# A change to a kernel

A Trainium2 kernel in raw Bass. Each change is traced through the code before it is run; then its result is given, and at the end why.

## The inputs

From the reference program:

~~~python
kernel_name = 'mk_adj_ffn_d1_adj_r2_5c47db'
~~~

The reference program's inputs, by name, type and shape:

~~~text
x: float32 [2048, 256]
adj: int32 [2048, 2048]
nodemask: int32 [2048]
L0_gnn_h_target: float32 [2048, 256]
L0_gnn_ln1_scale: float32 [256]
L0_gnn_ln1_bias: float32 [256]
L0_gnn_Wq: float32 [256, 256]
L0_gnn_bq: float32 [256]
L0_gnn_Wk: float32 [256, 256]
L0_gnn_bk: float32 [256]
L0_gnn_Wv: float32 [256, 256]
L0_gnn_bv: float32 [256]
L0_gnn_Wo: float32 [256, 256]
L0_gnn_bo: float32 [256]
L0_gnn_ln2_scale: float32 [256]
L0_gnn_ln2_bias: float32 [256]
L0_gnn_W1: float32 [256, 1024]
L0_gnn_W2: float32 [1024, 256]
L0_ffn_gate_w: float32 [8, 256]
L0_ffn_w1: float32 [8, 1024, 256]
L0_ffn_b1: float32 [8, 1024]
L0_ffn_w2: float32 [8, 256, 1024]
L0_ffn_b2: float32 [8, 256]
~~~

## The kernel

This version passes the check below. Parts that the changes do not touch are left out, as marked.

~~~python
from contextlib import ExitStack
import concourse.bass as bass
from concourse import mybir
ALU = mybir.AluOpType
ACT = mybir.ActivationFunctionType
AX = mybir.AxisListType
F32 = mybir.dt.float32
F32R = mybir.dt.float32r
BF16 = mybir.dt.bfloat16
F16 = mybir.dt.float16
I32 = mybir.dt.int32
U32 = mybir.dt.uint32
P = 128
EPS = 1e-5
NO_EDGE = -(2.0**100)
WSCALE = 64.0
def at_least(eng, sem, value):
    if not isinstance(value, int) or value > 0:
        eng.wait_ge(sem, value)
def graph_attention_and_experts(nc, x, adj, adjT, nodemask, h_target, ln1_scale, ln1_bias, Wq, bq, Wk, bk, Wv, bv,
                                Wo, bo, ln2_scale, ln2_bias, W1, W2, gate_wT, w1T, b1, w2T, b2, out, stop=9):
    T, D = x.shape
    NT = T // P
    DC = D // P
    H = 8
    HD = D // H
# ... lines 27 to 29 left out
    GT = 4
    NG = NT // GT
    QSCALE = float(HD) ** -0.5
    KR = 3 * HD
    F = W1.shape[1]
    FC = F // P
    E, _, HE = w1T.shape
    HC = HE // P
    ctx = ExitStack()
    with ctx:
        def sem(name):
            return ctx.enter_context(nc.semaphore(name))
# ... lines 42 to 51 left out
        ps = ctx.enter_context(nc.psum_tensor("ps", [P, 8, 512], F32))
        ident = sb("ident", [P, P], F32)
        identb = sb("identb", [P, P], BF16)
        m01 = sb("m01", [P, NT], F32)
        minus_half = sb("minus_half", [P, NT], F32)
# ... lines 57 to 64 left out
        ctx.enter_context(ph12)
        v_all = sb("v_all", [P, NT, H, 2, HD], F32, ph12)
        x_in = sem("x_in")
        h_in = sem("h_in")
        small_in = sem("small_in")
        w_in = sem("w_in")
        stat_step = sem("stat_step")
# ... lines 72 to 77 stand in the diff
        hs_ready = sem("hs_ready")
        ht_ready = sem("ht_ready")
        tr_ready = sem("tr_ready")
        tr_copied = sem("tr_copied")
        kq_ready = sem("kq_ready")
        kq_high = sem("kq_high")
        kq_split = sem("kq_split")
        v_ready = sem("v_ready")
        v_ones = sem("v_ones")
        v_stored = sem("v_stored")
        kq_out = [sem("kq_out0"), sem("kq_out1")]
        ht_out = sem("ht_out")
        wq_scaled = sem("wq_scaled")
        pool_step = sem("pool_step")
        with ph1:
            def s1(name, shape, dt):
                return sb(name, shape, dt, ph1)
            xs = s1("xs", [P, NT, D], F32)
            hh = s1("hh", [P, NT, D], F32)
            sT = s1("sT", [P, 2, DC, GT * P], F32)
            kq_hi = s1("kq_hi", [P, 2, 512], F32R)
            kq_lo = s1("kq_lo", [P, 2, 512], F32R)
            wqkv = s1("wqkv", [P, 3, DC, D], F32)
            ln_s = s1("ln_s", [P, D], F32)
            ln_b = s1("ln_b", [P, D], F32)
            bv_b = s1("bv_b", [P, D], F32)
            bkq = s1("bkq", [P, 2, DC], F32)
            nm_i = s1("nm_i", [P, NT], I32)
            stats = s1("stats", [P, 3, NT, 6], F32)
            mean = s1("mean", [P, 3, NT], F32)
            var = s1("var", [P, 3, NT], F32)
            rstd = s1("rstd", [P, 3, NT], F32)
            tmp = s1("tmp", [P, 4, NT], F32)
            block = nc.Block()
            with block:
                @block.sync
                def _(sp):
                    sp.dma_start(xs[:, :, :], x.rearrange("(i p) d -> p i d", p=P)).then_inc(x_in, 16)
                    sp.dma_start(hh[:, :, :], h_target.rearrange("(i p) d -> p i d", p=P)).then_inc(h_in, 16)
                    sp.dma_start(ln_s[:, :], ln1_scale.partition_broadcast(P)).then_inc(small_in, 16)
                    sp.dma_start(ln_b[:, :], ln1_bias.partition_broadcast(P)).then_inc(small_in, 16)
                    sp.dma_start(nm_i[:, :], nodemask.rearrange("(i p) -> p i", p=P),
                                 allow_slow_non_contiguous=True).then_inc(small_in, 16)
                    sp.dma_start(bv_b[:, :], bv.partition_broadcast(P)).then_inc(small_in, 16)
                    for n, w in enumerate((Wk, Wq, Wv)):
                        sp.dma_start(wqkv[:, n, :, :], w.rearrange("(c p) n -> p c n", p=P)).then_inc(w_in, 16)
                    for n, w in enumerate((bk, bq)):
                        sp.dma_start(bkq[:, n, :], w.rearrange("(c p) -> p c", p=P),
                                     allow_slow_non_contiguous=True).then_inc(w_in, 16)
                    for n, stack in enumerate((k_stack, q_stack)):
                        with sp.Fori(0, NG) as g:
                            for c in range(DC):
                                sp.wait_ge(kq_split, n * NG * DC + DC * g + c + 1)
                                for r, part in enumerate((kq_hi, kq_lo, kq_hi) if n == 0 else (kq_hi, kq_hi, kq_lo)):
                                    sp.dma_start(stack[4 * c:4 * c + 4, r, :, bass.ds(g * 512, 512)],
                                                 part[:, c, :].bitcast(F32))\
                                        .then_inc(kq_out[c], 16)
                    sp.wait_ge(ht_ready, NT)
                    sp.dma_start(ht_rows.rearrange("(i p) d -> p i d", p=P), hh[:, :, :]).then_inc(ht_out, 16)
                    sp.wait_ge(ht_out, 16)
                    for c in range(DC):
                        sp.wait_ge(kq_out[c], 2 * NG * 3 * 16)
                @block.gpsimd
                def _(pool):
                    pool.memset(minus_half[:, :], -0.5).then_inc(const_ready, 1)
                    pool.memset(v_all[:, :, :, 1, :], 1.0).then_inc(v_ones, 1)
                    pool.memset(ident[:, :], 0.0).then_inc(pool_step, 1)
                    pool.memset(identb[:, :], 0.0).then_inc(pool_step, 1)
                    pool.wait_ge(pool_step, 2)
                    for m in (ident, identb):
# ... lines 148 to 161 stand in the diff
                    def then(ins):
                        steps[0] += 1
                        ins.then_inc(stat_step, 1)
                        dve.wait_ge(stat_step, steps[0])
                    def moments(n):
                        e, o = stats[:, n, :, 1], stats[:, n, :, 4]
                        dve.tensor_tensor(tmp[:, 0, :], e, o, ALU.add)
                        dve.tensor_tensor(tmp[:, 1, :], e, o, ALU.subtract)
                        then(dve.tensor_tensor(tmp[:, 2, :], stats[:, n, :, 2], stats[:, n, :, 5], ALU.add))
                        dve.tensor_scalar(mean[:, n, :], tmp[:, 0, :], 0.5, None, ALU.mult)
                        then(dve.tensor_tensor(tmp[:, 3, :], tmp[:, 1, :], tmp[:, 1, :], ALU.mult))
# ... lines 173 to 216 stand in the diff
                            dve.wait_ge(kq_high, k + 1)
                            dve.scalar_tensor_tensor(out=kq_lo[:, c, :], in0=ps[:, 2 + c, :], scalar=bkq[:, n, c:c + 1],
                                                     in1=kq_hi[:, c, :].bitcast(F32), op0=ALU.add, op1=ALU.subtract)\
                                .then_inc(kq_split, 1)
                    with dve.Fori(0, NG) as g:
                        split_low(0, g)
                        for i in range(GT):
                            dve.wait_ge(v_ready, GT * g + i + 1)
                            dve.tensor_tensor(v_all[:, GT * g + i, :, 0, :],
# ... lines 226 to 295 stand in the diff
        UPT = T // 512
        maxima_scores = sem("maxima_scores")
        maxima_read = sem("maxima_read")
        negmax_ready = sem("negmax_ready")
        negmax_turned = sem("negmax_turned")
        shift_high = sem("shift_high")
        shift_split = sem("shift_split")
# ... lines 303 to 315 left out
        ones_ready = sem("ones_ready")
        ph2 = ExitStack()
        with ph2:
            def s2(name, shape, dt):
                return sb(name, shape, dt, ph2)
            ks = s2("ks", [KR + 2, H, T], F32R)
            qs = s2("qs", [KR + 2, 4, TB], F32R)
            maskA = s2("maskA", [P, TPB, T], BF16)
            maskB = s2("maskB", [P, 2, NT, TB], BF16)
# ... lines 325 to 340 left out
            block = nc.Block()
            with block:
                @block.sync
                def _(sp):
                    def load_q(n, b, h):
                        sp.dma_start(qs[0:KR, h % 4, :].bitcast(F32), q_rows[h, :, bass.ds(b * TB, TB)])\
# ... lines 347 to 349 left out
                    def load_adjB(b, h):
                        sp.dma_start(adjB[:, h % 2, :, :], adjT_t[:, 2 * h:2 * h + 2, bass.ds(b * TB, TB)])\
                            .then_inc(adjB_in[h % 2], 16)
                    def store_shift(n, h):
                        sp.wait_ge(shift_split, n + 1)
                        for r, rows in enumerate((shift_hi, shift_lo)):
                            sp.dma_start(qs[KR + r:KR + r + 1, h % 4, :].bitcast(F32), rows[:, h % 2, :].bitcast(F32))\
                                .then_inc(shift_rows[h % 4], 16)
                    def store_context(n, b, h):
                        wait_apart(sp, context_summed, n + 2)
                        at = bass.ds(b * TB, TB)
# ... lines 361 to 363 left out
                    sp.dma_start(ks[0:KR, 0, :].bitcast(F32), k_rows[0, :, :]).then_inc(k_in[0], 16)
                    for a in range(2):
                        load_adjA(a, a)
                    for h in range(1, 3):
                        load_q(h, 0, h)
                        sp.dma_start(ks[0:KR, h, :].bitcast(F32), k_rows[h, :, :]).then_inc(k_in[h], 16)
# ... lines 370 to 378 left out
                    for h in range(3, H):
                        sp.dma_start(ks[0:KR, h, :].bitcast(F32), k_rows[h, :, :]).then_inc(k_in[h], 16)
                    with sp.Fori(0, NB) as b:
# ... lines 382 to 395 left out
                            if h == H - 1:
                                store_context(n, b, h)
                    for i in range(2):
                        sp.wait_ge(context_out[i], 16 + 32 * NB * H // 2)
                    for i in range(4):
                        sp.wait_ge(q_in[i], 16 * (NB * H // 4 + (1 if i < 3 else 0)))
                        sp.wait_ge(shift_rows[i], 32 * (NB * H // 4 + (1 if i == 0 else 0)))
# ... lines 403 to 411 stand in the diff
                        dve.memset(credit[:, 3 + i:4 + i], 0.0).then_inc(context_out[i], 16)
                    def mask_a(b, a):
                        dve.wait_ge(adjA_in[a % 2], 16 * (b * (TPB // 2) + a // 2 + 1))
                        dve.tensor_scalar(maskA[:, a, :], adjA[:, a % 2, :], 0.0, NO_EDGE, ALU.is_equal, ALU.mult)\
                            .then_inc(maskA_ready, 1)
                    def mask_b(b, h):
                        dve.wait_ge(adjB_in[h % 2], 16 * (b * (H // 2) + h // 2 + 1))
                        dve.tensor_scalar(maskB[:, b % 2, 2 * h:2 * h + 2, :], adjB[:, h % 2, :, :], 0.0, NO_EDGE,
                                          ALU.is_equal, ALU.mult).then_inc(maskB_ready, 1)
                    def turned_shift(n, par):
# ... lines 422 to 425 left out
                        dve.tensor_tensor(shift_lo[:, par, :], turned, shift_hi[:, par, :].bitcast(F32),
                                          ALU.subtract).then_inc(shift_split, 1)
                    def add_halves(n, b, h):
                        dve.wait_ge(context_out[h % 2], 16 + 32 * (b * (H // 2) + h // 2))
                        dve.wait_ge(part_ready, n + 1)
                        dve.tensor_tensor(total[:, h % 2, :], ps[0:2 * HD, 6 + h % 2, :], part[:, :], ALU.add)\
                            .then_inc(context_summed, 1)
                    def maxima(n, par, beside):
                        for u in range(UNITS):
                            a, k = u // UPT, u % UPT
                            wait_apart(dve, maxima_scores, UNITS * n + u + 1)
                            dve.tensor_tensor_reduce(masked[:, k, :], ps[:, u % 2, :],
                                                     maskA[:, a, k * 512:(k + 1) * 512],
                                                     1.0, NO_EDGE, ALU.add, ALU.max,
# ... lines 440 to 469 left out
                    with dve.Fori(0, NB) as b:
                        for h in range(H):
                            step(b * H + h, b, h)
                @block.scalar
                def _(act):
                    def copy_half(n, h):
                        act.wait_ge(context_added, 8 * n + 10)
                        act.wait_ge(context_summed, n + 1)
                        act.activation(part[:, :], ps[2 * HD:4 * HD, 6 + h % 2, :], ACT.Copy).then_inc(part_ready, 1)
                    act.wait_ge(ones_ready, 1)
                    act.activation(credit[0:2, 5:6], ks[KR:KR + 2, 0, 0:1].bitcast(F32), ACT.Copy)\
                        .then_inc(weights_ready, 1)
                    with act.Fori(0, NB) as b:
                        for h in range(H):
                            n = b * H + h
                            for j in range(8):
                                act.wait_ge(scores_ready, 8 * n + j + 1)
                                act.wait_ge(context_added, 8 * n + j + 1)
                                act.activation(weights[:, j % 2, :, :], ps[:, 2 + 2 * (j % 2):4 + 2 * (j % 2), :],
                                               ACT.Exp).then_inc(weights_ready, 1)
                                if j == 0 and h:
                                    copy_half(n - 1, h - 1)
                            if h == H - 1:
                                copy_half(n, h)
                @block.tensor
                def _(pe):
                    def piece(n, b, h, u):
# ... lines 497 to 500 left out
                        at_least(pe, maxima_read, UNITS * n + u - 1)
                        pe.matmul(ps[:, u % 2, :], qs[0:KR, h % 4, a * P:(a + 1) * P],
                                  ks[0:KR, h, k * 512:(k + 1) * 512], start=True, stop=True)\
# ... lines 504 to 509 left out
                    def key_scores(n, b, h, j):
# ... lines 511 to 514 left out
                        at_least(pe, weights_ready, 8 * n + j)
                        for i in range(2):
                            bank = ps[:, 2 + 2 * (j % 2) + i, :]
                            pe.matmul(bank, ks[:, h, (2 * j + i) * P:(2 * j + i + 1) * P], qs[:, h % 4, :],
                                      start=True, stop=False)
                            mm = pe.matmul(bank, identb[:, :], maskB[:, b % 2, 2 * j + i, :], start=False, stop=True)
                        mm.then_inc(scores_ready, 1)
                    def add_context(n, h, j):
                        pe.wait_ge(weights_ready, 8 * n + j + 2)
                        for i in range(2):
                            mm = pe.matmul(ps[2 * i * HD:2 * (i + 1) * HD, 6 + h % 2, :],
                                           v_all[:, 2 * j + i, h, :, :].rearrange("p t d -> p (t d)"),
# ... lines 527 to 540 stand in the diff
                            n = b * H + h
                            b1_, h1 = (b, h + 1) if h + 1 < H else (b + 1, 0)
                            b2_, h2 = (b, h + 2) if h + 2 < H else (b + 1, h + 2 - H)
                            for j in range(8):
                                piece(n + 2, b2_, h2, 2 * j)
                                if j < 7:
                                    key_scores(n, b, h, j + 1)
                                else:
# ... lines 549 to 559 left out
        ROW = 272
# ... lines 561 to 588 left out
        def stage_high(act, s, n):
            act.wait_ge(wst_in[n], 16 * s + 16)
            act.activation(wall[:, s, n, 0, :], wst[:, n, :], ACT.Copy, scale=WSCALE).then_inc(wst_high[n], 1)
        def stage_low(dve, s, n):
            dve.wait_ge(wst_high[n], s + 1)
            dve.scalar_tensor_tensor(out=wall[:, s, n, 1, :], in0=wst[:, n, :], scalar=WSCALE,
                                     in1=wall[:, s, n, 0, :], op0=ALU.mult, op1=ALU.subtract)\
# ... lines 596 to 599 left out
        with ph3:
# ... lines 601 to 627 left out
            rows = s3("rows", [P, TPB, ROW], F32)
# ... lines 629 to 648 left out
            tokens = s3("tokens", [P, NT], F32)
# ... lines 650 to 702 left out
            block = nc.Block()
            with block:
                @block.sync
                def _(sp):
                    def load_inv(b):
                        for h in range(H):
                            at = h % (H // DC) * HD
                            sp.dma_start(rT[at:at + HD, h // (H // DC), :],
                                         inv_sums[h, bass.ds(b * TB, TB)].partition_broadcast(HD)).then_inc(inv_in, 16)
# ... lines 712 to 716 left out
                    def load_h(b, p):
                        sp.dma_start(htb[:, p, :, :], ht_rows[bass.ds(b * TB, TB), :]
                                     .rearrange("(a p) d -> p a d", p=P)).then_inc(h3_in[p], 16)
                    def load_x(b, p):
                        sp.dma_start(xb[:, p, :, :], x[bass.ds(b * TB, TB), :]
# ... lines 722 to 730 left out
                    for n, w in enumerate((W1, W2)):
# ... lines 732 to 738 left out
                    def load_context(b, at):
                        wait_apart(sp, attn_ready, TPB * b)
                        sp.dma_start(cT[:, :, :], ctx_cols[:, bass.ds(at * TB, TB)]
                                     .rearrange("(c p) t -> p c t", p=P)).then_inc(ctx_in, 16)
                        load_inv(at)
                    def store_x1(b, bb, p):
                        sp.wait_ge(x1_ready, TPB * (b + 1) + 1)
                        load_h((b + 2) % NB, p)
                        sp.dma_start(sum_rows[bass.ds(b * TB, TB), :].rearrange("(a p) d -> p a d", p=P),
# ... lines 748 to 752 left out
                    with sp.Fori(0, NB // 2) as bb:
# ... lines 754 to 763 left out
                    for e in range(E):
                        r = sp.value_load(counts[0:1, 0, e:e + 1], min_val=0, max_val=T)
                        sp.dma_start(expert_rows[bass.ds(r + e * REGION, P), :], pad[:, :]).then_inc(pads_out, 16)
# ... lines 767 to 773 left out
                @block.gpsimd
                def _(pool):
                    pool.memset(pad[:, :], 0.0).then_inc(c3_step, 1)
                    pool.wait_ge(c3_step, 1)
                    pool.iota(pad[:, D + E:D + E + 1], pattern=[[0, 1]], base=T, channel_multiplier=1,
                              allow_small_or_imprecise_dtypes=True).then_inc(c3_ready, 1)
                    pool.iota(tokens[:, :], pattern=[[P, NT]], base=0, channel_multiplier=1,
# ... lines 781 to 788 left out
                    pool.memset(rows[:, :, D + E:ROW], 0.0).then_inc(c3_ready, 1)
# ... lines 790 to 794 left out
                    def inverse_root(k, b):
                        pool.wait_ge(var3[k], b + 1)
                        pool.tensor_tensor(mo3[:, k, 7, :], mo3[:, k, 6, :], minus_half[:, 0:TPB], ALU.pow)\
                            .then_inc(rstd3[k], 1)
# ... lines 799 to 807 left out
                    def scale_context(b):
                        pool.wait_ge(ctx_in, 16 * b + 16)
                        pool.wait_ge(inv_in, 16 * H * (b + 1))
                        pool.tensor_tensor(cT[:, :, :], cT[:, :, :], rT[:, :, :], ALU.mult).then_inc(ctx_scaled, 1)
# ... lines 812 to 824 left out
                    pool.wait_ge(scattered, 16 * (TOPK * NT + 1))
                @block.vector
                def _(dve):
# ... lines 828 to 843 left out
                    def moments(k, mark, settle):
# ... lines 845 to 855 left out
                        dve.scalar_tensor_tensor(out=m[:, 6, :], in0=m[:, 2, :], scalar=1.0 / D, in1=m[:, 5, :],
                                                 op0=ALU.mult, op1=ALU.add).then_inc(var3[k], 1)
# ... lines 858 to 874 left out
                    def second_norm(b, p, at):
# ... lines 876 to 883 left out
                        for a in range(TPB):
                            dve.tensor_tensor(u3[:, a, :], u3[:, a, :], s2_b[:, :], ALU.mult).then_inc(h2_scaled, 1)
                        dve.wait_ge(h2_scaled, TPB * b + TPB)
                        for a in range(TPB):
                            dve.scalar_tensor_tensor(out=htb[:, p, a, :], in0=sh2_b[:, :],
                                                     scalar=m01[:, bass.ds(at + a, 1)], in1=u3[:, a, :],
                                                     op0=ALU.mult, op1=ALU.add).then_inc(h2_ready, 1)
# ... lines 891 to 918 left out
                    def expert_rows_of(b, p):
                        dve.wait_ge(rstd3[1], b + 1)
                        dve.wait_ge(scattered, 16 * TOPK * TPB * b + 16)
                        for a in range(TPB):
                            dve.tensor_scalar(rows[:, a, 0:D], xb[:, p, a, :], mo3[:, 1, 3, a:a + 1],
                                              mo3[:, 1, 7, a:a + 1], ALU.subtract, ALU.mult).then_inc(xn_ready, 1)
# ... lines 925 to 953 left out
                    def send(b):
# ... lines 955 to 968 left out
                        dve.tensor_copy(rows[:, :, D + E], tokens[:, bass.ds(b * TPB, TPB)]).then_inc(rows_ready, 1)
# ... lines 970 to 1038 left out
                    def then(ins):
                        steps[0] += 1
                        ins.then_inc(link_e, 1)
                        dve.wait_ge(link_e, steps[0])
# ... lines 1043 to 1067 left out
                def _(act):
                    def high_turned(b, p):
                        for c in range(DC):
                            act.wait_ge(h2T_ready, DC * b + c + 1)
                            act.activation(hT[:, p, 0, c, :], ps[:, 2 + c, :], ACT.Copy).then_inc(h2T_high, 1)
                    def hidden_high(b, f):
                        act.wait_ge(g_split, FC * b + f + 1)
                        act.wait_ge(up_ready, FC * b + f + 1)
                        act.activation(g32[:, f % 2, :], ps[:, f % 2, :], ACT.Gelu_apprx_tanh,
                                       scale=1.0 / WSCALE).then_inc(gelu_ready, 1)
                        act.wait_ge(gelu_ready, FC * b + f + 1)
                        act.wait_ge(down_done, FC * b + f + 1)
                        act.activation(gT[:, 0, f % 2, :], g32[:, f % 2, :], ACT.Copy).then_inc(g_high, 1)
                    def copy_xnT(b):
                        act.wait_ge(xnT_ready, b + 1)
                        act.activation(xnT[:, :, :], ps[:, 2:4, :], ACT.Copy).then_inc(xnT_copied, 1)
                    def gap_exponential(b):
                        act.wait_ge(gap_ready, b + 1)
                        act.activation(gap[:, 1, :], gap[:, 0, :], ACT.Exp).then_inc(gap_exp, 1)
                    for n in range(2):
                        stage_high(act, 0, n)
                    high_turned(0, 0)
                    with act.Fori(0, NB // 2) as bb:
                        for p in range(2):
                            b = 2 * bb + p
                            for f in range(FC):
                                hidden_high(b, f)
                                if f in (1, 3, 5):
                                    stage_high(act, *beside(p, f // 2, bb))
                                if p and f == 4:
                                    copy_xnT(b - 1)
                                if p and f == 7:
                                    gap_exponential(b - 1)
                            high_turned(b + 1, 1 - p)
                        copy_xnT(b)
                        gap_exponential(b)
                @block.tensor
                def _(pe):
                    def attention_out(b):
                        pe.wait_ge(ctx_scaled, b + 1)
                        for a in range(TPB):
                            for c in range(DC):
                                mm = pe.matmul(ps[:, 2 + a // 2, a % 2 * D:(a % 2 + 1) * D],
                                               cT[:, c, a * P:(a + 1) * P], wo[:, c, :],
                                               start=(c == 0), stop=(c == DC - 1))
                            mm.then_inc(attn_ready, 1)
                    def turn_h2(b, p):
                        pe.wait_ge(h2_ready, TPB * b + TPB)
                        for c in range(DC):
                            for a in range(TPB):
                                mm = pe.transpose(ps[:, 2 + c, a * P:(a + 1) * P], htb[:, p, a, c * P:(c + 1) * P],
                                                  ident[:, :])
                            mm.then_inc(h2T_ready, 1)
                    def hidden(b, p, f):
                        if f >= 2:
                            pe.wait_ge(gelu_ready, FC * b + f - 1)
                        for n, (w, h) in enumerate(((0, 0), (0, 1), (1, 0))):
                            for c in range(DC):
                                mm = pe.matmul(ps[:, f % 2, :], up(0, w, c, f), hT[:, p, h, c, :],
                                               start=(n == 0 and c == 0), stop=(n == 2 and c == DC - 1))
                        mm.then_inc(up_ready, 1)
                    def back(b, f):
# ... lines 1130 to 1132 left out
                        for a in range(TPB):
                            for n, (g, w) in enumerate(((0, 0), (0, 1), (1, 0))):
                                mm = pe.matmul(ps[:, 4 + a, 0:D], gT[:, g, f % 2, a * P:(a + 1) * P], down(0, w, f),
                                               start=(f == 0 and n == 0), stop=(f == FC - 1 and n == 2))
                        mm.then_inc(down_done, 1)
                    def turn_xn(b):
                        pe.wait_ge(xn_ready, TPB * b + TPB)
                        for c in range(DC):
                            for a in range(TPB):
                                mm = pe.transpose(ps[:, 2 + c, a * P:(a + 1) * P], rows[:, a, c * P:(c + 1) * P],
                                                  ident[:, :])
                        mm.then_inc(xnT_ready, 1)
                    def gates(b):
                        pe.wait_ge(xnT_copied, b + 1)
                        for a in range(TPB):
                            for c in range(DC):
                                mm = pe.matmul(ps[:, 2, a * E:(a + 1) * E], xnT[:, c, a * P:(a + 1) * P],
                                               gw[:, c, :], start=(c == 0), stop=(c == DC - 1))
                        mm.then_inc(gates_ready, 1)
                    def ranks(b):
# ... lines 1153 to 1157 left out
                        for k in range(TPB):
                            mm = pe.matmul(ps[:, 3, TPB * E:(TPB + 1) * E], onesb[:, :], member[:, k, :],
                                           start=(k == 0), stop=(k == TPB - 1))
                        mm.then_inc(rank_ready, 1)
# ... lines 1162 to 1205 left out
        with ph4:
# ... lines 1207 to 1235 left out
            block = nc.Block()
            with block:
                @block.sync
                def _(sp):
                    for q in range(2):
                        sp.dma_start(xr[:, q, :], expert_rows[bass.ds(first_row(sp, q), P), :]).then_inc(row_in[q], 16)
                    for s in LATE:
                        for n in range(2):
                            load_stage(sp, s, n)
                    with sp.Fori(0, NBLK // 2) as jj:
                        for q in range(2):
                            j = 2 * jj + q
                            sp.wait_ge(xT_ready, j + 1)
                            sp.wait_ge(meta_ready, j + 1)
                            sp.dma_start(xr[:, q, :], expert_rows[bass.ds(first_row(sp, j + 2), P), :])\
                                .then_inc(row_in[q], 16)
                    for q in range(2):
                        sp.wait_ge(added[q], 16 * (NBLK // 2 + 1))
                    sp.dma_start(out[:, :], sum_rows[0:T, :]).then_inc(out_done, 16)
                    sp.wait_ge(out_done, 16)
                    for q in range(2):
                        sp.wait_ge(row_in[q], 16 * (NBLK // 2 + 1))
                @block.gpsimd
                def _(pool):
                    for i in range(2):
                        pool.dma_start(sum_rows[T + i * (P // 2):T + (i + 1) * (P // 2), :],
                                       pad[i * (P // 2):(i + 1) * (P // 2), 0:D]).then_inc(added[i], 16)
                    with pool.Fori(0, NBLK // 2) as jj:
                        for q in range(2):
                            j = 2 * jj + q
                            pool.wait_ge(y_step, 2 * j + 2)
                            pool.wait_ge(y_ready, j + 3)
                            wait_apart(pool, added[1 - q], 16 * (jj + 1 + q))
                            pool.indirect_dma_start(
                                out=sum_rows[:, :], in_=y4[:, q, :], in_offset=None,
                                out_offset=bass.IndirectOffsetOnAxis(ap=ids[:, q, :], axis=0),
                                bounds_check=T + P - 1, compute_op=ALU.add).then_inc(added[q], 16)
                @block.vector
                def _(dve):
# ... lines 1275 to 1315 left out
                def _(act):
                    def high_rows(j, q):
                        act.wait_ge(xT_ready, j + 1)
                        act.activation(xT[:, q, 0, :], ps[:, 6 + q, 0:D], ACT.Copy).then_inc(xT_high, 1)
                    def middle(j, q):
                        e = expert(act, j)
                        for m in range(HC):
                            if m % 4 == 0:
                                act.wait_ge(mid_ready, 2 * j + m // 4 + 1)
                            act.activation(g4[:, q, m * P:(m + 1) * P],
                                           ps[:, 2 * q + m // 4, m % 4 * P:(m % 4 + 1) * P], ACT.Gelu,
                                           bias=b1s[:, e, m:m + 1], scale=1.0 / WSCALE).then_inc(mid_gelu, 1)
                        act.wait_ge(mid_gelu, HC * j + HC)
                        act.activation(gT4[:, 0, q, :], g4[:, q, :], ACT.Copy).then_inc(mid_high, 1)
                    for n in range(2):
                        stage_high(act, LATE[0], n)
                    act.wait_ge(c_in, 32)
                    for q in range(2):
                        high_rows(q, q)
                    middle(0, 0)
                    for n in range(2):
                        stage_high(act, LATE[1], n)
                    with act.Fori(0, NBLK // 2) as jj:
                        for q in range(2):
                            j = 2 * jj + q
                            high_rows(j + 2, q)
                            middle(j + 1, 1 - q)
                @block.tensor
                def _(pe):
                    def turn_rows(j, q, loads):
                        pe.wait_ge(row_in[q], loads)
                        for c in range(DC):
                            mm = pe.transpose(ps[:, 6 + q, c * P:(c + 1) * P], xr[:, q, c * P:(c + 1) * P],
                                              ident[:, :])
                        mm.then_inc(xT_ready, 1)
                    def first_half(j, q, e):
# ... lines 1352 to 1355 left out
                        for m in range(HC):
                            for c in range(DC):
                                for n, (w, x_) in enumerate(((0, 0), (0, 1), (1, 0))):
                                    mm = pe.matmul(ps[:, 2 * q + m // 4, m % 4 * P:(m % 4 + 1) * P],
                                                   up(s, w, c, m), xT[:, q, x_, c * P:(c + 1) * P],
                                                   start=(n == 0 and c == 0), stop=(n == 2 and c == DC - 1))
                            if m % 4 == 3:
                                mm.then_inc(mid_ready, 1)
                    def second_half(j, q, e):
# ... lines 1365 to 1367 left out
                        for m in range(HC):
                            for n, (g, w) in enumerate(((0, 0), (0, 1), (1, 0))):
                                mm = pe.matmul(ps[:, 4 + q, 0:D], gT4[:, g, q, m * P:(m + 1) * P], down(s, w, m),
                                               start=(m == 0 and n == 0), stop=(m == HC - 1 and n == 2))
                        mm.then_inc(end_ready, 1)
# ... lines 1373 to 1411 left out
~~~

## The check

Each version is built for the chip and then run in the instruction-level simulator with its race detector on. The run must end, and the outputs must be finite and agree with the reference within bounds. A version can fail by a data race, a semaphore race, a deadlock, NaN or inf, wrong values, a read of memory that it has not written, or a refusal by the build. The simulator fills memory that was never written with NaN and refuses most reads of bytes that still belong to an earlier tile. The race detector takes semaphore waits and drains, with what follows from them, as order. Queue order serves between TensorE's matmuls and transposes, except in the row-tile case below; on another engine it does not order a compute instruction's write after an earlier compute instruction's read, whatever the distance. It also counts as data races, when nothing orders them, two engines on one PSUM bank and 32-partition quadrant, reads included; two matmuls from different row tiles of one tiling mode into one bank and quadrant; and two Pool instructions in which different Q7 cores both read or both write the same 16 partitions, the cores being counted from each operand's start partition. A wait on an engine's compute instruction covers its earlier compute instructions. Most reads of SBUF or PSUM bytes last written under another tensor's name are refused, padding included.

## Change 1, to the kernel above

~~~diff
--- before.py
+++ after.py
@@ -72,6 +72,7 @@
         var_ready = sem("var_ready")
         rstd_ready = sem("rstd_ready")
         dve_step = sem("dve_step")
+        xn_ready1 = sem("xn_ready1")
         xn_scaled = sem("xn_scaled")
         hn_ready = sem("hn_ready")
         hn_scaled = sem("hn_scaled")
@@ -148,14 +149,20 @@
                         pool.affine_select(out=m[:, :], in_=m[:, :], compare_op=ALU.not_equal, fill=1.0, base=0,
                                            pattern=[[-1, P]], channel_multiplier=1).then_inc(const_ready, 1)
                     pool.wait_ge(const_ready, 1)
-                    for n in range(3):
-                        pool.wait_ge(var_ready, n + 1)
+                    def inverse_root(n, turn):
+                        pool.wait_ge(var_ready, turn)
                         pool.tensor_tensor(rstd[:, n, :], var[:, n, :], minus_half[:, :], ALU.pow)\
                             .then_inc(rstd_ready, 1)
+                    def scale_rows(rows, normalised, scaled):
+                        for i in range(NT):
+                            pool.wait_ge(normalised, i + 1)
+                            pool.tensor_tensor(rows[:, i, :], rows[:, i, :], ln_s[:, :], ALU.mult).then_inc(scaled, 1)
+                    inverse_root(0, 1)
+                    inverse_root(2, 2)
                     pool.wait_ge(small_in, 64)
-                    with pool.Fori(0, NT) as i:
-                        pool.wait_ge(hn_ready, i + 1)
-                        pool.tensor_tensor(hh[:, i, :], hh[:, i, :], ln_s[:, :], ALU.mult).then_inc(hn_scaled, 1)
+                    scale_rows(xs, xn_ready1, xn_scaled)
+                    inverse_root(1, 3)
+                    scale_rows(hh, hn_ready, hn_scaled)
                 @block.vector
                 def _(dve):
                     steps = [0]
@@ -173,44 +180,46 @@
                         then(dve.tensor_scalar(tmp[:, 3, :], tmp[:, 3, :], 0.25, EPS, ALU.mult, ALU.add))
                         dve.scalar_tensor_tensor(out=var[:, n, :], in0=tmp[:, 2, :], scalar=1.0 / D, in1=tmp[:, 3, :],
                                                  op0=ALU.mult, op1=ALU.add).then_inc(var_ready, 1)
-                    for n, (src, arrived) in enumerate(((xs, x_in), (hh, h_in))):
-                        dve.wait_ge(arrived, 16)
-                        with dve.Fori(0, NT) as i:
+                    def tile_stats(n, src, done):
+                        for i in range(NT):
                             dve.bn_stats(stats[:, n, i, :], src[:, i, :]).then_inc(dve_step, 1)
-                        dve.wait_ge(dve_step, NT * (n + 1))
+                        dve.wait_ge(dve_step, done)
                         moments(n)
-                        if n == 0:
-                            dve.wait_ge(small_in, 64)
-                            then(dve.tensor_scalar(m01[:, :], nm_i[:, :], 1.0, None, ALU.is_equal))
-                            dve.wait_ge(w_in, 16 * 5)
-                            dve.tensor_scalar(wqkv[:, 1, :, :], wqkv[:, 1, :, :], QSCALE, None, ALU.mult)\
-                                .then_inc(wq_scaled, 1)
-                            dve.tensor_scalar(bkq[:, 1, :], bkq[:, 1, :], QSCALE, None, ALU.mult)\
-                                .then_inc(wq_scaled, 1)
+                    def normalise(n, rows, done):
+                        for i in range(NT):
+                            dve.tensor_scalar(rows[:, i, :], rows[:, i, :], mean[:, n, i:i + 1],
+                                              rstd[:, n, i:i + 1], ALU.subtract, ALU.mult).then_inc(done, 1)
+                    def shift(rows, scaled, done):
+                        for i in range(NT):
+                            dve.wait_ge(scaled, i + 1)
+                            dve.scalar_tensor_tensor(out=rows[:, i, :], in0=ln_b[:, :], scalar=m01[:, i:i + 1],
+                                                     in1=rows[:, i, :], op0=ALU.mult, op1=ALU.add).then_inc(done, 1)
+                    dve.wait_ge(x_in, 16)
+                    tile_stats(0, xs, NT)
+                    dve.wait_ge(small_in, 64)
+                    then(dve.tensor_scalar(m01[:, :], nm_i[:, :], 1.0, None, ALU.is_equal))
                     dve.wait_ge(rstd_ready, 1)
-                    with dve.Fori(0, NT) as i:
-                        dve.tensor_scalar(xs[:, i, :], xs[:, i, :], mean[:, 0, bass.ds(i, 1)], rstd[:, 0, bass.ds(i, 1)],
+                    for i in range(NT):
+                        dve.tensor_scalar(xs[:, i, :], xs[:, i, :], mean[:, 0, i:i + 1], rstd[:, 0, i:i + 1],
                                           ALU.subtract, ALU.mult).then_inc(dve_step, 1)
-                        dve.wait_ge(dve_step, 2 * NT + 2 * i + 1)
+                        dve.wait_ge(dve_step, NT + 2 * i + 1)
                         dve.bn_stats(stats[:, 2, i, :], xs[:, i, :]).then_inc(dve_step, 1)
-                    dve.wait_ge(dve_step, 4 * NT)
+                    dve.wait_ge(dve_step, 3 * NT)
                     moments(2)
+                    dve.wait_ge(w_in, 16 * 5)
+                    dve.tensor_scalar(wqkv[:, 1, :, :], wqkv[:, 1, :, :], QSCALE, None, ALU.mult)\
+                        .then_inc(wq_scaled, 1)
+                    dve.tensor_scalar(bkq[:, 1, :], bkq[:, 1, :], QSCALE, None, ALU.mult)\
+                        .then_inc(wq_scaled, 1)
                     dve.wait_ge(rstd_ready, 2)
+                    then(dve.tensor_tensor(rstd[:, 2, :], rstd[:, 2, :], m01[:, :], ALU.mult))
+                    normalise(2, xs, xn_ready1)
+                    dve.wait_ge(h_in, 16)
+                    tile_stats(1, hh, 4 * NT)
+                    shift(xs, xn_scaled, hs_ready)
+                    dve.wait_ge(rstd_ready, 3)
                     then(dve.tensor_tensor(rstd[:, 1, :], rstd[:, 1, :], m01[:, :], ALU.mult))
-                    with dve.Fori(0, NT) as i:
-                        dve.tensor_scalar(hh[:, i, :], hh[:, i, :], mean[:, 1, bass.ds(i, 1)], rstd[:, 1, bass.ds(i, 1)],
-                                          ALU.subtract, ALU.mult).then_inc(hn_ready, 1)
-                    dve.wait_ge(rstd_ready, 3)
-                    then(dve.tensor_tensor(rstd[:, 2, :], rstd[:, 2, :], m01[:, :], ALU.mult))
-                    base = 4 * NT
-                    with dve.Fori(0, NT) as i:
-                        dve.tensor_scalar(xs[:, i, :], xs[:, i, :], mean[:, 2, bass.ds(i, 1)], rstd[:, 2, bass.ds(i, 1)],
-                                          ALU.subtract, ALU.mult).then_inc(dve_step, 1)
-                        dve.wait_ge(dve_step, base + 2 * i + 1)
-                        dve.tensor_tensor(xs[:, i, :], xs[:, i, :], ln_s[:, :], ALU.mult).then_inc(dve_step, 1)
-                        dve.wait_ge(dve_step, base + 2 * i + 2)
-                        dve.scalar_tensor_tensor(out=xs[:, i, :], in0=ln_b[:, :], scalar=m01[:, bass.ds(i, 1)],
-                                                 in1=xs[:, i, :], op0=ALU.mult, op1=ALU.add).then_inc(hs_ready, 1)
+                    normalise(1, hh, hn_ready)
                     def split_low(n, g):
                         for c in range(DC):
                             k = n * NG * DC + DC * g + c
@@ -226,70 +235,69 @@
                                               ps[:, 4 + i, 0:D].rearrange("p (h d) -> p h d", d=HD),
                                               bv_b[:, :].rearrange("p (h d) -> p h d", d=HD), ALU.add)\
                                 .then_inc(v_stored, 1)
-                    with dve.Fori(0, NT) as i:
-                        dve.wait_ge(hn_scaled, i + 1)
-                        dve.scalar_tensor_tensor(out=hh[:, i, :], in0=ln_b[:, :], scalar=m01[:, bass.ds(i, 1)],
-                                                 in1=hh[:, i, :], op0=ALU.mult, op1=ALU.add).then_inc(ht_ready, 1)
+                    shift(hh, hn_scaled, ht_ready)
                     with dve.Fori(0, NG) as g:
                         split_low(1, g)
                 @block.scalar
                 def _(act):
                     act.wait_ge(w_in, 16 * 5)
-                    for n in range(2):
-                        if n:
+                    def copy_turned(k):
+                        act.wait_ge(tr_ready, k + 1)
+                        act.activation(sT[:, k % 2, :, :], ps[:, 0:2, :], ACT.Copy).then_inc(tr_copied, 1)
+                    copy_turned(0)
+                    for k in range(2 * NG):
+                        n = k // NG
+                        if k == NG:
                             act.wait_ge(wq_scaled, 2)
-                        for g in range(NG):
-                            k = n * NG + g
-                            act.wait_ge(tr_ready, k + 1)
-                            act.activation(sT[:, n, :, :], ps[:, 0:2, :], ACT.Copy).then_inc(tr_copied, 1)
-                            for c in range(DC):
-                                act.wait_ge(kq_ready, DC * k + c + 1)
-                                at_least(act, kq_out[c], 48 * k)
-                                act.activation(kq_hi[:, c, :], ps[:, 2 + c, :], ACT.Identity, bias=bkq[:, n, c:c + 1])\
-                                    .then_inc(kq_high, 1)
+                        if k + 1 < NG:
+                            copy_turned(k + 1)
+                        for c in range(DC):
+                            act.wait_ge(kq_ready, DC * k + c + 1)
+                            at_least(act, kq_out[c], 48 * k)
+                            act.activation(kq_hi[:, c, :], ps[:, 2 + c, :], ACT.Identity, bias=bkq[:, n, c:c + 1])\
+                                .then_inc(kq_high, 1)
+                        if NG <= k + 1 < 2 * NG:
+                            copy_turned(k + 1)
                 @block.tensor
                 def _(pe):
                     pe.wait_ge(const_ready, 3)
                     pe.wait_ge(w_in, 16 * 5)
-                    def turn(src, ready, n, g, first):
-                        k = n * NG + g
+                    def turn(k):
+                        n, g = k // NG, k % NG
+                        src, ready = ((xs, hs_ready), (hh, ht_ready))[n]
+                        at_least(pe, tr_copied, k)
                         for i in range(GT):
                             pe.wait_ge(ready, GT * g + i + 1)
-                            if i == 0 and not first:
-                                pe.wait_ge(tr_copied, k)
                             for c in range(DC):
                                 mm = pe.transpose(ps[:, c, i * P:(i + 1) * P],
                                                   src[:, GT * g + i, c * P:(c + 1) * P], ident[:, :])
                         mm.then_inc(tr_ready, 1)
+                    def project(k):
+                        for c in range(DC):
+                            at_least(pe, kq_split, DC * (k - 1) + c + 1 if k else 0)
+                            for j in range(DC):
+                                mm = pe.matmul(ps[:, 2 + c, :], wqkv[:, k // NG, j, c * P:(c + 1) * P],
+                                               sT[:, k % 2, j, :], start=(j == 0), stop=(j == DC - 1))
+                            mm.then_inc(kq_ready, 1)
+                    def values(g):
+                        for i in range(GT):
+                            at_least(pe, v_stored, GT * (g - 1) + i + 1 if g else 0)
+                            for j in range(DC):
+                                mm = pe.matmul(ps[:, 4 + i, 0:D], sT[:, g % 2, j, i * P:(i + 1) * P],
+                                               wqkv[:, 2, j, :], start=(j == 0), stop=(j == DC - 1))
+                            mm.then_inc(v_ready, 1)
+                    turn(0)
+                    for k in range(2 * NG):
+                        if k == NG:
+                            pe.wait_ge(wq_scaled, 2)
                         pe.wait_ge(tr_copied, k + 1)
-                    def project(n, g, first):
-                        k = n * NG + g
-                        for c in range(DC):
-                            if not first:
-                                pe.wait_ge(kq_split, DC * (k - 1) + c + 1)
-                            for j in range(DC):
-                                mm = pe.matmul(ps[:, 2 + c, :], wqkv[:, n, j, c * P:(c + 1) * P], sT[:, n, j, :],
-                                               start=(j == 0), stop=(j == DC - 1))
-                            mm.then_inc(kq_ready, 1)
-                    def values(g, first):
-                        for i in range(GT):
-                            if not first:
-                                pe.wait_ge(v_stored, GT * (g - 1) + i + 1)
-                            for j in range(DC):
-                                mm = pe.matmul(ps[:, 4 + i, 0:D], sT[:, 0, j, i * P:(i + 1) * P], wqkv[:, 2, j, :],
-                                               start=(j == 0), stop=(j == DC - 1))
-                            mm.then_inc(v_ready, 1)
-                    turn(xs, hs_ready, 0, 0, True)
-                    project(0, 0, True)
-                    values(0, True)
-                    for g in range(1, NG):
-                        turn(xs, hs_ready, 0, g, False)
-                        project(0, g, False)
-                        values(g, False)
-                    pe.wait_ge(wq_scaled, 2)
-                    for g in range(NG):
-                        turn(hh, ht_ready, 1, g, False)
-                        project(1, g, False)
+                        if k + 1 < NG:
+                            turn(k + 1)
+                        project(k)
+                        if k < NG:
+                            values(k)
+                        if NG <= k + 1 < 2 * NG:
+                            turn(k + 1)
         if stop == 1:
             return
         UNITS = TPB * T // 512
@@ -403,9 +411,11 @@
                     for i in range(2):
                         sp.wait_ge(adjA_in[i], 16 * (NB + 1) * TPB // 2)
                         sp.wait_ge(adjB_in[i], 16 * (NB + 1) * H // 2)
+                @block.gpsimd
+                def _(pool):
+                    pool.memset(ks[KR:KR + 2, :, :].bitcast(F32), 1.0).then_inc(ones_ready, 1)
                 @block.vector
                 def _(dve):
-                    dve.memset(ks[KR:KR + 2, :, :].bitcast(F32), 1.0).then_inc(ones_ready, 1)
                     dve.memset(credit[:, 0:1], 0.0).then_inc(context_summed, 1)
                     for i in range(2):
                         dve.memset(credit[:, 1 + i:2 + i], 0.0).then_inc(context_added, 1)
@@ -527,14 +537,14 @@
                                            weights[:, j % 2, i, :],
                                            start=(j == 0), stop=(j == 7), tile_position=(0, 2 * i * HD))
                         mm.then_inc(context_added, 1)
-                    pe.wait_ge(ones_ready, 1)
-                    pe.wait_ge(v_ones, 1)
                     for u in range(UNITS):
                         piece(0, 0, 0, u)
                     pe.wait_ge(negmax_ready, TPB)
                     pe.transpose(ps[0:TPB, 6, 0:P], negmax[:, 0, :], ident[:, :]).then_inc(negmax_turned, 1)
                     for u in range(UNITS):
                         piece(1, 0, 1, u)
+                    pe.wait_ge(ones_ready, 1)
+                    pe.wait_ge(v_ones, 1)
                     key_scores(0, 0, 0, 0)
                     with pe.Fori(0, NB) as b:
                         for h in range(H):
~~~

### Trace

1. The diff, in order:
- One semaphore, `xn_ready1`, is added.
- Pool: `inverse_root(0,1)`, `(2,2)`, `(1,3)`, and `scale_rows` for `xs` and `hh` (`rstd`, `var`, `ln_s`, `xn_scaled`, `hn_scaled`).
- Vector: statistics, normalise and shift reordered and unrolled (`stats`, `tmp`, `mean`, `dve_step`); the Wq/bq scaling moves later.
- Vector tail: `shift(hh, hn_scaled, ht_ready)`.
- Scalar: `copy_turned(k)` writes `sT[:, k % 2]` and runs ahead for k+1 < NG.
- TensorE: `turn`, `project`, `values` are pipelined over banks 0-1, 2-3 and 4-7.
- Phase 2: the ones memset on `ks[KR:KR+2]` moves to Pool, and the PE waits on `ones_ready` and `v_ones` move behind the pieces.

2. Shapes. `add_context` covers keys by j = 0..7, two tiles each, so T = 2048, NT = 16 and NG = 4. Two HD-row pairs reach partition 4·HD = 128, so HD = 32, D = 256, DC = 2, KR = 96.

3. `dve_step` counts. `tile_stats(0, xs, NT)` gives 16 increments and waits 16. In the next loop trip i waits `NT + 2 * i + 1`: 17 at i=0, 31 at i=7, 47 at i=15. Each trip adds two, so each wait needs its own in-place write. The total is 48 = `3 * NT`. `tile_stats(1, hh, 4 * NT)` adds 16 and waits 64. All increments come from Vector in queue order, so no wait has two candidate increments.

4. Can a second `moments` overwrite `tmp` while the first one's last instruction reads `tmp[:, 2]` and `tmp[:, 3]`? Between `moments(0)` and `moments(2)` stands `then(...)` on m01, whose wait covers earlier Vector instructions. Between `moments(2)` and `moments(1)` stands the rstd[:, 2] `then`. Inside `moments`, every consumer follows a `then`. The Trainium skill's Vector page warns that a DRAIN does not make a same-engine read-after-write safe; these are real waits.

5. Pool turns. `moments` runs in order 0, 2, 1, so `var_ready` becomes 1, 2, 3 and matches turns 1, 2, 3 for indices 0, 2, 1. `rstd_ready` 1, 2, 3 likewise meets Vector's three waits. `rstd[:, 2, :]` is multiplied by m01 only after 2, and `rstd[:, 1, :]` only after 3. Mean rows 2 and 1 are covered by later `then` waits.

6. `xs` life. The first normalise and `bn_stats` end at the 48 wait, then `normalise(2, xs, xn_ready1)` writes in place. Pool waits `xn_ready1` i+1 (1, 8, 16), multiplies, and increments `xn_scaled`. Vector's `shift` waits `xn_scaled` i+1 and writes `hs_ready`. PE waits `hs_ready` up to 16. Each handover has its wait. `ln_s` is guarded by `small_in` 64 on Pool, the full count of four DMAs, and `ln_b` by Vector's own 64. `xn_scaled` existed already and no other printed phase 1 line increments it.

7. Do Pool and Vector wait on each other? Pool, inside `scale_rows(xs)`, needs only `xn_ready1`, fully issued before `tile_stats(1)`. Vector increments `var_ready` to 3 before `shift(xs)`. Pool then finishes `xs`, takes `inverse_root(1, 3)`, and Vector proceeds to `normalise(1, hh, hn_ready)`. There is no cycle. `hh` is rewritten only after the 64 wait. Its chain `hn_ready`, `hn_scaled`, `ht_ready` mirrors step 6, and the SP store waits `ht_ready` 16.

8. Pool cores. All new Pool operands in phase 1 start at partition 0 over 128 partitions, so each core stays on its own 16 partitions. All are SBUF, legal for Pool.

9. Moved weight scaling. `w_in` is awaited at 80, all five DMAs. PE waits `wq_scaled` 2 at k == 4 before `project(4)`, and ACT does so before using `bkq[:, 1]`. Vector's own read of `bkq[:, 1]` in `split_low(1, g)` follows many waits. Earlier readers touch rows 0 and 2 only.

10. Does `copy_turned(2)` overwrite `sT[:, 0]` while PE reads it? PE order: turn(0); k=0: turn(1), project(0), values(0); k=1: turn(2), project(1), values(1). `copy_turned(2)` waits `tr_ready` 3, which comes from turn(2), issued after values(0). The skill's TensorE page has matmuls completing in program order, so the slot is free. k=2: turn(3) follows project(1)/values(1), guarding `sT[:, 1]`. At k=3 turn(4) follows values(3), and `copy_turned(4)` reuses slot 0. For k=4..6, turn(k+1) follows project(k), and the slot reused was last read by values(3) for k=4 and by project(k-1) for k=5 and 6. k=7 turns nothing.

11. Banks 0-1: turn(k) waits `tr_copied` k: none, 1, 4, 7 for k = 0, 1, 4, 7, so ACT has copied the previous group. Banks 2-3: project(k) waits `kq_split` 2(k-1)+c+1; that Vector read itself followed `kq_high`, so ACT's read is covered. Banks 4-7: values(g) waits `v_stored` 4(g-1)+i+1. No shared bank is left unordered.

12. Is there a cycle among ACT, PE and Vector? ACT at k=0 takes copy 1 before evacuating project(0), and PE issues turn(1) before project(0), needing from ACT only `tr_copied` 1. At k=1 both do turn/copy 2 first. At k=3 PE issues project(3) and values(3) before turn(4); ACT evacuates group 3 before `copy_turned(4)`. Vector can therefore finish all four value groups, reach `shift(hh)` and feed `ht_ready`. For k>=4 evacuation precedes the copy on ACT and project precedes turn on PE. SP's `kq_out[c]` reaches 48k from k groups of three DMAs. No cycle appears.

13. Phase 2 memset. `ks[96:98]` is SBUF, viewed as F32, so Pool may write it; SP loads `ks[0:96]`, disjoint. The readers are ACT's `ks[KR:KR+2, 0, 0:1]` after `ones_ready` 1, and PE's `key_scores` on `ks[:, h, ...]`, now after the moved wait. `piece` reads `ks[0:KR]` and `qs[0:KR]`, so it needs no ones. The negmax transpose uses `ident` from phase 1. `v_all` is first read in `add_context`, behind `v_ones`.

14. Did the old early PE wait order anything else? The credit memsets stood after the ones memset, so it never ordered them. PE still waits `negmax_ready`, a Vector increment behind them, before `add_context`, so the first `context_added` counts cannot be mixed. Most of lines 497-514 and the end of the block are left out; the printed lines show no further reader of the ones rows.

15. Weighing. The riskiest new access is ACT's overwrite of `sT[:, k % 2]`, closed by `act.wait_ge(tr_ready, k + 1)` with turn placed behind the previous projection. Arithmetic per row is unchanged, and only one semaphore is added. The forecast is a pass, with slight doubt for lines left out.

Verdict before the run: it passes the check (chance of passing: 90 in 100).

### Result

The version passed the check.

## Why change 1 passed

A near version deadlocked:

~~~text
DeadlockException: Deadlock detected!
simulate(): machine quiescent with 23 timeline(s) still parked — deadlock:
  core 0 I-414: parked on SemWait { wait: SyncWait { sync_type: semaphore, id: 118, ant_name: Some("kq_high"), wait_mode: sem_ge_reg, wait_value: None, wait_reg: Some("DVE_tmp_411") }, receive_overhead_ns: 7 }
  core 0 I-529: parked on SemWait { wait: SyncWait { sync_type: semaphore, id: 115, ant_name: Some("tr_ready"), wait_mode: sem_ge_imm, wait_value: Some(5), wait_reg: None }, receive_overhead_ns: 8 }
[cut]
~~~

From that version to this one (the hunks that bear on the fault; 3 others are left out):

~~~diff
--- before.py
+++ after.py
@@ -250,5 +250,5 @@
                         if k == NG:
                             act.wait_ge(wq_scaled, 2)
-                        if k + 1 < 2 * NG:
+                        if k + 1 < NG:
                             copy_turned(k + 1)
                         for c in range(DC):
@@ -257,4 +257,6 @@
                             act.activation(kq_hi[:, c, :], ps[:, 2 + c, :], ACT.Identity, bias=bkq[:, n, c:c + 1])\
                                 .then_inc(kq_high, 1)
+                        if NG <= k + 1 < 2 * NG:
+                            copy_turned(k + 1)
                 @block.tensor
                 def _(pe):
~~~

The easiest break was the handover from group 3 to group 4, where the source changes from `xs` to `hh`. TensorE issues `project(3)` and `values(3)` before `turn(4)`. That turn waits `ht_ready`, which comes from `shift(hh, hn_scaled, ht_ready)`, placed after Vector's loop of `split_low(0, g)`. Its last trip, g=3, needs `kq_high` 7 and 8, ScalarE's evacuations of `project(3)`.

The passing ScalarE code makes these first: `if k + 1 < NG` is false at k=3, and `if NG <= k + 1 < 2 * NG` places `copy_turned(4)` after them.

The near version used `if k + 1 < 2 * NG`, so at k=3 ScalarE waited for `tr_ready` 5 before either evacuation. I-529 names that wait. I-414 is parked on `kq_high` with a `DVE_tmp_411` register value, likely Vector's `split_low(0, g)` at g=3. The cycle is ScalarE on turn(4), TensorE on `ht_ready`, Vector on `kq_high`, and back to ScalarE. The TensorE wait is cut from the message and is likely.

The deciding rule comes from the code: a wait blocks the later instructions of its engine, so no instruction may wait on a result that needs one queued behind it. The message confirms the two ends.

On a chip. No chip run of this version is shown, and a pass in the simulator leaves that open.

The trace in hindsight. The forecast was right. Step 12 decided it: "ACT evacuates group 3 before `copy_turned(4)`. Vector can therefore finish all four value groups, reach `shift(hh)` and feed `ht_ready`." That is exactly the order the near version lacked. Step 15 ranked the `sT` overwrite as the riskiest access, though the near run shows the queue order at k=3 as the place that broke. Step 14 rested partly on left-out lines for what precedes `negmax_ready` and for other readers of the ones rows; the pass settles that doubt for the simulator.

To carry over. When copies are issued one group ahead across engines, trace the trip where the source changes, and check that no engine waits for the next group's data before issuing the evacuation that data depends on.
